# A change to a kernel

A Trainium2 kernel in Tile. Each change is traced through the code before it is run; then its result is given, and at the end why.

## The inputs

From the reference program:

~~~python
kernel_name = 'mk_macaron_d2_jaxref_r8_38b5b1'
~~~

The reference program's inputs, by name, type and shape:

~~~text
L0_attn_x: float32 [8, 256, 128]
L0_attn_w_q: float32 [128, 128]
L0_attn_w_k: float32 [128, 128]
L0_attn_w_v: float32 [128, 128]
L0_attn_w_o: float32 [128, 128]
L0_ffn_W_in: float32 [128, 128]
L0_ffn_in_norm_w: float32 [128]
L0_ffn_Wr: float32 [8, 128]
L0_ffn_expert_bias: float32 [8]
L0_ffn_Wg: float32 [8, 512, 128]
L0_ffn_Wu: float32 [8, 512, 128]
L0_ffn_Wd: float32 [8, 128, 512]
L0_ffn_enorm_w: float32 [8, 128]
L0_ffn_out_norm_w: float32 [128]
L0_ffn_W_out: float32 [128, 128]
L1_attn_W_uv: float32 [128, 256]
L1_attn_W_o: float32 [128, 128]
L1_attn_rpe_in_w: float32 [1, 32]
L1_attn_rpe_hid_w: float32 [3, 32, 32]
L1_attn_rpe_ln_g: float32 [3, 32]
L1_attn_rpe_ln_b: float32 [3, 32]
L1_attn_rpe_out_w: float32 [32, 128]
L1_attn_decay_gamma: float32 [128]
L1_ffn_W_r: float32 [128, 128]
L1_ffn_W_k: float32 [128, 128]
L1_ffn_W_v: float32 [128, 128]
L1_ffn_mu_r: float32 [128]
L1_ffn_mu_k: float32 [128]
~~~

## The kernel

This version passes the check below. Parts that the changes do not touch are left out, as marked.

~~~python
from contextlib import ExitStack
from functools import partial
import concourse.bass as bass
import concourse.tile as tile
from concourse import mybir
from concourse.bass import ts
from concourse.masks import make_identity
from concourse._compat import with_exitstack
F32 = mybir.dt.float32
AF = mybir.ActivationFunctionType
ALU = mybir.AluOpType
AX = mybir.AxisListType
PSUM = bass.MemoryType.PSUM
P = 128
B, S, D = 8, 256, 128
NCH = 4
TPC = 4
CT = TPC * P
H, HD = 16, 8
E, DFF = 8, 512
NFC = DFF // P
FEAT, LAYERS = 32, 3
RMS_EPS = 1.1920928955078125e-07
LN_EPS = 1e-05
GAMMA_LOW = 0.99
BIG = 1e30
I32 = mybir.dt.int32
NTOK = B * S
ROW = D + 1
# ... lines 30 to 37 stand in the diff
EARLY = (0, 4), (4, 4), (8, 4), (12, 4)
LATE = (0, 4), (4, 4), (8, 4), (12, 2), (14, 2)
WALL = 3 * DFF + D
NEXT = (
    "01021030210201301201023003120021021"
    "21110203301231200230013112030301131"
    "12203211210230320131222233313133203"
# ... lines 45 to 47 left out
TABLE = 2 * E + E * E + NSING * E + 2 * NT * E + NT + 3 * E
@with_exitstack
def macaron_kernel(ctx: ExitStack, tc: tile.TileContext, a: dict, out: bass.AP):
    nc = tc.nc
    const = ctx.enter_context(tc.tile_pool(name="const", bufs=1))
    resid = ctx.enter_context(tc.tile_pool(name="resid", bufs=1))
    norm = ctx.enter_context(tc.tile_pool(name="norm", bufs=2))
    small = ctx.enter_context(tc.tile_pool(name="small", bufs=4))
    xntp = ctx.enter_context(tc.tile_pool(name="xntp", bufs=4))
    banks = ctx.enter_context(ExitStack())
    psum = banks.enter_context(tc.tile_pool(name="psum", bufs=1, space=PSUM))
    turn = {"bank": 0, "pair": 0, "side": ("sa",)}
    def bank(name, tag=None):
        if tag is None or tag == "side":
            tags = ("sa", "sb", "px", "py", "pz") if tag is None else turn["side"]
            tag = tags[turn["bank"] % len(tags)]
            turn["bank"] += 1
        if tag[0] == "p":
            return bank_pair(name, tag)[:, 0, :]
        return psum.tile([P, 512], F32, tag=tag, name=name)
    def bank_pair(name, tag=None):
        if tag is None:
            tag = ("px", "py", "pz")[turn["pair"] % 3]
            turn["pair"] += 1
        return psum.tile([P, 2, 512], F32, tag=tag, name=name)
    ident = const.tile([P, P], F32, tag="ident", name="ident")
    make_identity(nc, ident)
    ln_eps = const.tile([P, 1], F32, tag="ln_eps", name="ln_eps")
    nc.gpsimd.memset(ln_eps, LN_EPS)
    mhalf = const.tile([P, 1], F32, tag="mhalf", name="mhalf")
# ... lines 78 to 83 stand in the diff
    def load_x(c):
        nc.sync.dma_start(xs[c], x_src[:, ts(c, TPC), :])
    def pack(name, widths, rows=P):
        t = const.tile([rows, sum(widths)], F32, tag=name, name=name)
        nc.sync.dma_start(t, a[name])
        cuts, o = [], 0
# ... lines 90 to 94 left out
    win, wr_t, inw, eb, tri, slot, base, order, owner, zrow, tokid = pack(
# ... lines 96 to 98 left out
    tokid = tokid.rearrange("p (t k) -> p t k", k=2).bitcast(I32)
    for c in range(1, NCH):
        load_x(c)
    ones = const.tile([P, P], F32, tag="ones", name="ones")
    nc.vector.memset(ones, 1.0)
    warm = const.tile([P, 1], F32, tag="warm", name="warm")
# ... lines 105 to 107 left out
    hss = [tc.dram_tile([HS_ROWS, ROW], F32, name=f"hs{f}") for f in range(2)]
# ... lines 109 to 128 left out
    def bc_last(ap, n):
        return ap.unsqueeze(len(ap.shape)).to_broadcast([*ap.shape, n])
# ... lines 131 to 135 left out
        nc.scalar.activation(dst, dst, AF.Sqrt, bias=eps, scale=1.0 / D)
        nc.vector.reciprocal(dst, dst)
    def both(*pieces):
        def run():
            for piece in pieces:
                piece()
        return run
    def keep_warm(out, n):
        for o in range(0, n, 4):
            m = min(4, n - o) * P
            nc.tensor.matmul(out[:, 0:m], ident, dft[:, 0, 0:m], start=True, stop=True)
    tf = const.tile([P, 4, D], F32, tag="tf", name="tf")
    filt = const.tile([P, 2, D], F32, tag="filt", name="filt")
    rpe = ctx.enter_context(tc.tile_pool(name="rpe", bufs=2))
    def filter_pieces():
        st = {}
# ... lines 152 to 157 left out
            bs = rpe.tile([P, 2, 6], F32, tag="st", name=f"rpe_st{l}")
# ... lines 159 to 167 left out
        def scaled(l):
# ... lines 169 to 174 left out
            row = [P, 2, FEAT]
# ... lines 176 to 178 left out
        def turned(name):
            src = st["hn"]
            pt = bank(f"prpe_{name}", "sa")[0:FEAT, 0:S]
            for i in range(2):
                nc.tensor.transpose(pt[:, ts(i, P)], src[:, i, :], ident)
            st["ht"] = rpe.tile([FEAT, S], F32, tag="ht", name=f"rpe_ht_{name}")
            nc.vector.tensor_copy(st["ht"], pt)
        def hidden(l):
            ph = bank(f"prh{l}", "sa")[:, 0 : 2 * FEAT].rearrange("p (i f) -> p i f", i=2)
            for i in range(2):
                nc.tensor.matmul(ph[:, i, :], st["ht"][:, ts(i, P)], rpe_hid[:, l, :], start=True, stop=True)
# ... lines 190 to 192 left out
        def last():
            pp = bank("prt", "sa")[:, 0 : 2 * D].rearrange("p (i d) -> p i d", i=2)
            for i in range(2):
                nc.tensor.matmul(pp[:, i, :], st["ht"][:, ts(i, P)], rpe_out, start=True, stop=True)
            nc.vector.tensor_copy(filt, pp)
        pieces = [first]
        for l in range(LAYERS):
            pieces += [
# ... lines 201 to 203 left out
                partial(hidden, l),
            ]
        return pieces + [partial(turned, "out"), last]
    def decay_pieces():
        st = {}
        def base_():
# ... lines 210 to 217 stand in the diff
                nc.scalar.activation(dec[:, i, :], st["lg"], AF.Exp, scale=idx_col[:, i : i + 1])
            nc.vector.tensor_mul(filt, filt, dec)
        def transform():
            pf = bank("ptf", "sb").rearrange("p (q d) -> p q d", q=4)
            for q in range(4):
                for i in range(2):
                    nc.tensor.matmul(
                        pf[:, q, :], dft[:, i, ts(q, P)], filt[:, i, :], start=(i == 0), stop=(i == 1)
                    )
            nc.vector.tensor_copy(tf, pf)
        return [base_, power, transform]
    win_r = const.tile([P, D + E], F32, tag="win_r", name="win_r")
    wmean = const.tile([P, 1], F32, tag="wmean", name="wmean")
    def fold_in():
        nc.vector.tensor_reduce(wmean, win, AX.X, ALU.add)
        nc.vector.tensor_scalar(wmean, wmean, 1.0 / D, None, ALU.mult)
        nc.vector.tensor_scalar(win, win, wmean, None, ALU.subtract)
        wrn = const.tile([P, E], F32, tag="wrn", name="wrn")
        nc.vector.tensor_scalar(wrn, wr_t, inw, None, ALU.mult)
        warm_i = bank("warm_i", "sb")
        for i in range(9):
            nc.tensor.matmul(warm_i[:, ts(i % 4, P)], ident, ident, start=True, stop=True)
        pwr = bank("pwr", "sa")[:, 0 : D + E]
# ... lines 241 to 243 left out
    wout_o = const.tile([P, D], F32, tag="wout_o", name="wout_o")
# ... lines 245 to 253 left out
    thr, upto, nth, tof, eof, tid, vals = cuts((2, E), (E, E), (NSING, E), (NT, E), (NT, E), (NT,), (3, E))
    hrows = [const.tile([P, TPC, 2, ROW], F32, tag=f"hrow{c}", name=f"hrow{c}") for c in range(NCH)]
    lsel = const.tile([P, NCH * TPC, 2], F32, tag="lsel", name="lsel")
    ahead = const.tile([P, NCH * TPC + 1, E], F32, tag="ahead", name="ahead")
    nc.vector.memset(ahead[:, 0, :], 0.0)
    def dispatch(f, i, parts, mp):
        t0, nt = parts[i]
        n = f"f{f}_{i}"
        st = {}
# ... lines 263 to 266 left out
        def turned():
            pt = bank(f"pxt_{n}", "sa")
# ... lines 269 to 305 left out
        def summed():
            ri = small.tile([P, nt], F32, tag="ri", name=f"ri_{n}")
            nc.vector.scalar_tensor_tensor(ri, st["ss"], 1.0 / D, st["z"], ALU.mult, ALU.add)
            if f == 0:
                nc.vector.tensor_copy(hrow[:, :, :, D].bitcast(I32), tokid[:, slots])
            if f == 0 or i >= len(parts) - 2:
                nc.scalar.activation(ri, ri, AF.Sqrt)
            else:
                power_of(ri, ri, mhalf.to_broadcast([P, nt]))
            st["ri"] = ri
# ... lines 316 to 318 left out
        def logits():
            st["lg"] = small.tile([P, nt, E], F32, tag="lg", name=f"lg_{n}")
            nc.vector.tensor_mul(st["lg"], st["u"][:, :, D : D + E], bc_last(st["ri"], E))
# ... lines 322 to 325 left out
        def choice(k):
            sh = [P, nt, E]
# ... lines 328 to 344 left out
        def ranked():
            sh, sh2 = [P, nt, E], [P, nt, 2, E]
# ... lines 347 to 351 left out
            nc.tensor.matmul(pr, ones, ahead[:, slots, :], start=False, stop=True)
            both = small.tile(sh2, F32, tag="both", name=f"both_{n}")
            nc.vector.tensor_mul(both, st["lg"].unsqueeze(2).to_broadcast(sh2), one)
            nc.vector.tensor_reduce(lsel[:, slots, :], both, AX.X, ALU.add)
            st["pr"], st["both"] = pr, both
        def placed():
            sh, sh2 = [P, nt, E], [P, nt, 2, E]
            one, pr, both = st["one"], st["pr"], st["both"]
            at = small.tile(sh, F32, tag="at_row", name=f"at_row_{n}")
            nc.vector.tensor_add(at, pr, base.unsqueeze(1).to_broadcast(sh))
            nc.vector.tensor_mul(both, at.unsqueeze(2).to_broadcast(sh2), one)
            pos = small.tile([P, nt, 2], F32, tag="pos", name=f"pos_{n}")
            nc.vector.tensor_reduce(pos, both, AX.X, ALU.add)
            st["posi"] = small.tile([P, nt, 2], I32, tag="posi", name=f"posi_{n}")
# ... lines 366 to 369 left out
        def rows(ts_=range(nt)):
            for t in ts_:
                if paced:
                    nc.vector.tensor_copy(st["posi"][:, t, :], st["pos"][:, t, :])
                for k in range(2):
                    ins = nc.gpsimd.indirect_dma_start(
                        out=hss[f],
                        out_offset=bass.IndirectOffsetOnAxis(ap=st["posi"][:, t, k : k + 1], axis=0),
                        in_=hrow[:, t, k, :],
                        in_offset=None,
# ... lines 380 to 385 stand in the diff
            start, places = both(summed, inverted, logits, scaled), both(ranked, placed)
            if i == 0:
                return both(turned, measured), *halves, lambda: None, start, *choices, places, rows
            return turned, *halves, measured, start, *choices, places, rows
        if i < len(parts) - 2:
            return turned, *halves, measured, summed, logits, scaled, *choices, both(ranked, placed), rows
        return turned, halves[0], measured, summed, inverted, logits, scaled, *choices, ranked, placed, rows
    def counts(f):
        pc = bank(f"pcnt_{f}", "sb")[:, 0:E]
        nc.tensor.matmul(pc, ones, ahead[:, NCH * TPC, :], start=True, stop=True)
        return pc
    def zeros(pc, mp):
        at = mp.tile([P, E], F32, tag="zat", name="zat", bufs=1)
        nc.vector.tensor_mul(at, pc, owner)
        row = mp.tile([P, 1], F32, tag="zsum", name="zsum", bufs=1)
        nc.vector.tensor_reduce(row, at, AX.X, ALU.add)
        word = mp.tile([P, 1], I32, tag="zword", name="zword", bufs=1)
        nc.vector.scalar_tensor_tensor(word, row, float(ROW), zrow, ALU.mult, ALU.add)
        ins = nc.gpsimd.indirect_dma_start(
            out=hss[0].rearrange("n w -> (n w)").unsqueeze(1),
            out_offset=bass.IndirectOffsetOnAxis(ap=word, axis=0),
            in_=blank[0],
            in_offset=None,
# ... lines 409 to 481 stand in the diff
        nc.sync.dma_start(dst, zeros_)
    def weigh_up(f, mp):
        g = mp.tile([P, NCH * TPC, 2], F32, tag="gates", name=f"gates_{f}", bufs=1)
        mx = mp.tile([P, NCH * TPC], F32, tag="gmx", name=f"gmx_{f}", bufs=1)
        nc.vector.tensor_reduce(mx, lsel, AX.X, ALU.max)
        nc.vector.tensor_sub(g, lsel, bc_last(mx, 2))
        nc.scalar.activation(g, g, AF.Exp)
        nc.vector.tensor_reduce(mx, g, AX.X, ALU.add)
# ... lines 490 to 510 stand in the diff
        def turn_rows(t):
            n, m = f"f{f}_{t}", blocks(t)
            pt = bank(f"pht_{n}", "sa")[:, 0 : m * P]
# ... lines 514 to 520 stand in the diff
            ph = (ph if m == 2 else ph[:, 0:1]).rearrange("p i (k t) -> p (i k) t", t=m * P)
            for k in range(NFC):
                nc.tensor.matmul(
                    ph[:, k, :], w[t][:, o + k * P : o + k * P + P], ht[t], start=True, stop=True
                )
            return ph
        def gate(t):
            pg = hidden(t, "pg", 0)
            sg = mp.tile([P, NFC, TT], F32, tag="sg", name=f"sg_f{f}_{t}", bufs=1)
            sg = sg[:, :, 0 : blocks(t) * P]
            nc.scalar.activation(sg, pg, AF.Silu)
            return sg
        def up(t, sg):
            pu = hidden(t, "pu", DFF)
            hg[t] = mp.tile([P, NFC, TT], F32, tag="hg", name=f"hg_f{f}_{t}", bufs=2)
            hg[t] = hg[t][:, :, 0 : blocks(t) * P]
            nc.vector.tensor_mul(hg[t], pu, sg)
        def down(t):
            n, m = f"f{f}_{t}", blocks(t)
            py = bank(f"py_{n}", "sb")[:, 0 : m * D].rearrange("p (s d) -> p s d", s=m)
            for s in range(m):
                for k in range(NFC):
                    nc.tensor.matmul(
                        py[:, s, :],
                        hg[t][:, k, ts(s, P)],
                        w[t][:, 2 * DFF + k * D : 2 * DFF + k * D + D],
# ... lines 547 to 564 stand in the diff
                    out_offset=bass.IndirectOffsetOnAxis(ap=idx[:, s : s + 1], axis=0),
                    in_=yrow[:, s, :],
                    in_offset=None,
                    bounds_check=2 * NTOK - 1,
                    oob_is_err=False,
# ... lines 570 to 575 stand in the diff
                for fetch in (fetch_rows, fetch_weights) if f else (fetch_weights, fetch_rows):
                    fetch(t)
            turn_rows(turns[0])
            for i, t in enumerate(turns):
                sg = gate(t)
                if i + 1 < n:
                    turn_rows(turns[i + 1])
                up(t, sg)
                if i < len(pieces):
                    pieces[i]()
                if i > 0:
                    down(turns[i - 1])
                if i + 3 < n:
# ... lines 589 to 598 stand in the diff
        here, own = slice(t0, t0 + nt), range(nt)
        st = {} if st is None else st
        def work_(tag, name):
            tag = {"A": "acc", "B": "at", "C": "sq"}[tag]
            return norm.tile([P, TPC, D], F32, tag=tag, name=f"{name}_{n}")
        work = work or work_
        half = half or (lambda tag, name: bank(f"{name}_{n}", "side"))
        my = {}
        def fetch():
            if "y" not in st:
                st["y"] = mp.tile([P, 2, TPC, ROW], F32, tag="y", name=f"y_{n}", bufs=4 if f else 2)
            for k in range(2):
                r = k * NTOK + c * CT + t0 * P
                src = y2[r : r + nt * P, :].rearrange("(t p) c -> p t c", p=P)
                nc.sync.dma_start(st["y"][:, k, here], src)
        def sums():
            my["cf"] = small.tile([P, 2, nt], F32, tag="cf", name=f"cf_{n}")
            y = st["y"][:, :, here, D]
            nc.vector.tensor_scalar(my["cf"], y, 1.0 / D, RMS_EPS, ALU.mult, ALU.add)
            power_of(my["cf"], my["cf"], mhalf.unsqueeze(2).to_broadcast([P, 2, nt]))
        def added():
            y, cf = st["y"][:, :, here], my["cf"]
            at = slice(c * TPC + t0, c * TPC + t0 + nt)
            nc.vector.tensor_mul(cf, cf, gates[:, at, :].rearrange("p t k -> p k t"))
            acc = work("A", "acc")
            for t in own:
                nc.scalar.activation(acc[:, t], y[:, 0, t, 0:D], AF.Copy, scale=cf[:, 0, t : t + 1])
            for t in own:
# ... lines 627 to 630 left out
        def turned():
            acc = my["acc"]
            pt = half("a", "pan")
            for t in own:
                nc.tensor.transpose(pt[:, ts(t, P)], acc[:, t, :], ident)
            my["at"] = work("B", "at").rearrange("p t d -> p (t d)")
            nc.scalar.copy(my["at"][:, 0 : nt * P], pt[:, 0 : nt * P])
            my["ss"] = small.tile([P, nt], F32, tag="ss", name=f"oss_{n}")
            sq = work("C", "osq")
            for t in own:
                nc.scalar.activation(sq[:, t], acc[:, t], AF.Square, accum_out=my["ss"][:, t : t + 1])
        def produced():
            ri = small.tile([P, nt], F32, tag="ri", name=f"ori_{n}")
            nc.vector.tensor_scalar(ri, my["ss"], 1.0 / D, RMS_EPS, ALU.mult, ALU.add)
            power_of(ri, ri, mhalf.to_broadcast([P, nt]))
            pp = half("b", "pout").rearrange("p (t d) -> p t d", t=TPC)
            for t in own:
                nc.tensor.matmul(pp[:, t, :], my["at"][:, ts(t, P)], wout_o, start=True, stop=True)
            my["ri"], my["pp"] = ri, pp
        def update():
            x = xs[c][:, here]
            for t in own:
                nc.vector.scalar_tensor_tensor(
                    x[:, t], my["pp"][:, t], my["ri"][:, t : t + 1], x[:, t], ALU.mult, ALU.add
                )
        return fetch, sums, added, turned, produced, update
    def stagger(chunks, lag):
        n = len(chunks[0])
        for s in range(lag * (len(chunks) - 1) + n):
# ... lines 660 to 673 stand in the diff
        blank.append(qks[0].rearrange("p i g s -> p (i g s)")[:, 0 : 16 * ROW])
        nc.vector.memset(blank[0], 0.0)
        vs = [hp.tile([P, TPC, H, 32], F32, tag=f"v{i}", name=f"v{i}") for i in range(2)]
        ms = [hp.tile([P, 2, H, 32], F32, tag=f"m{i}", name=f"m{i}") for i in range(2)]
        def constant_pieces():
            def lanes(t):
                tc.keep_in_program_order(nc.gpsimd.memset(t, 0.0))
                for gp in range(2):
                    col = (HD + 1) * gp + HD
                    ones_col = t[:, :, ts(gp, H // 2), col : col + 1]
                    tc.keep_in_program_order(nc.gpsimd.memset(ones_col, 1.0))
            def clear(t):
                tc.keep_in_program_order(nc.gpsimd.memset(t, 0.0))
            def ones_row(t):
                row = onehot.unsqueeze(2).to_broadcast([P, 4, CT])
                tc.keep_in_program_order(nc.gpsimd.tensor_copy(t, row))
            return (
                [partial(lanes, t) for t in vs]
# ... lines 692 to 694 left out
        def attention(mixing, leaving, filter_ends):
            scale = HD**-0.5
            with tc.tile_pool(name="at2", bufs=2, reuse_waits="tile") as a2:
                lns, normed, flat, qkc, osbs, ccs, cts, ess, tops = ({} for _ in range(9))
                def norm_sums(c, tiles=(0, TPC)):
                    t0, nt = tiles
                    st = small.tile([P, nt, 6], F32, tag="ast", name=f"ast_{c}_{t0}")
# ... lines 702 to 710 left out
                def norm_rows(c, tiles=(0, TPC)):
                    t0, nt = tiles
# ... lines 713 to 724 left out
                def turn_rows(c, tiles=(0, TPC)):
                    t0, nt = tiles
                    pt = bank(f"pxn_a_{c}_{t0}", "side")
# ... lines 728 to 732 left out
                def to_heads(c, tiles=(0, TPC), part=None):
                    t0, nt = tiles
                    m = nt * P
                    if part != 1:
                        qkc[c, t0] = a2.tile([P, 2, CT], F32, tag="qkc", name=f"qkc_{c}_{t0}")[:, :, 0:m]
# ... lines 738 to 761 left out
                def values(c, tiles=(0, TPC)):
                    t0, nt = tiles
# ... lines 764 to 770 left out
                def turn_back(b):
                    pt = bank(f"pot_{b}", "sa")
# ... lines 773 to 775 left out
                    pt = pt.rearrange("p (n e) -> p n e", e=32)
                    pt = pt[:, :, 0 : 2 * (HD + 1)].rearrange("p n (k d) -> p n k d", k=2)
# ... lines 778 to 781 left out
                def turn_heads(b):
                    pc = bank(f"pcc_{b}", "sa")[:, 0:S]
                    for i in range(2):
                        rows = ccs[b][:, ts(i, H // 2)].rearrange("p n k d -> p (n k d)")
# ... lines 786 to 812 left out
                def weights(s, jp):
                    b, g, c, col = place(s)
                    sc = bank_pair(f"ps_{s}_{jp}", "pz").rearrange("p j (i k) -> p j i k", i=2)
                    def product(i, jj):
                        r = lane(jj, jp)
                        nc.tensor.matmul(
                            sc[:, jj, i, :],
                            ks[c][r, g, col + i * P : col + (i + 1) * P],
                            tops[s][r, :],
                            start=True,
                            stop=True,
                        )
                    return sc, product
# ... lines 826 to 835 left out
                def turn_top(s):
                    b, g, c, col = place(s)
                    pt = bank_pair(f"pmt_{s}", "py")[:, 0, 0:S]
# ... lines 839 to 955 left out
                room = {}
# ... lines 957 to 994 left out
                for s in range(last + 3):
                    turn["side"] = ("sa", "pz") if s <= 1 else ("sa",)
                    new, old, older = s < last, 1 <= s <= last, 2 <= s <= last + 1
                    two = []
                    if older:
                        two.append(weights(s - 2, 1))
                    if new:
                        two.append(scores(s, 0))
                    side_by_side(*two)
                    if older:
                        power(s - 2, 1, two[0][0])
                    if old:
                        turn_top(s - 1)
                    for step in places_[s, "a"]:
                        step()
                    turn["side"] = ("sa", "pz") if s == 0 else ("sa",)
                    if new:
                        top(s, 0, two[-1][0])
                    two = []
                    if old:
                        two.append(weights(s - 1, 0))
                    if new:
                        two.append(scores(s, 1))
                    side_by_side(*two)
                    if old:
                        power(s - 1, 0, two[0][0])
                    if new:
                        top(s, 1, two[-1][0])
                    if older:
# ... lines 1024 to 1030 stand in the diff
            tc.tile_pool(name="banks", bufs=1, space=PSUM, reuse_waits="tile") as bp,
        ):
            def work(c, tag, name, shape=(P, TPC, D)):
                return wp.tile(list(shape), F32, tag=f"{tag}{c}", name=f"{name}_{c}")
            def half(c, tag, name):
                return bp.tile([P, 512], F32, tag=f"b{tag}{c}", name=f"{name}_{c}")
            def tokens(ap):
                return ap.rearrange("p (t d) -> p t d", t=TPC)
            def normed(c, n):
                st = {}
                def sums():
# ... lines 1042 to 1049 left out
                    nc.vector.tensor_scalar(rs, mv[:, :, 1], LN_EPS, None, ALU.add)
                    power_of(rs, rs, mhalf.to_broadcast([P, TPC]))
                    st["mv"], st["rs"] = mv, rs
                def rows():
                    off = small.tile([P, TPC], F32, tag="off", name=f"off_{n}_{c}")
                    nc.vector.scalar_tensor_tensor(
                        off, st["mv"][:, :, 0], -1.0, st["rs"], ALU.mult, ALU.mult
                    )
                    st["xn"] = work(c, "A", f"xn_{n}")
                    for t in range(TPC):
                        nc.scalar.activation(
# ... lines 1061 to 1063 left out
                            bias=off[:, t : t + 1],
                            scale=st["rs"][:, t : t + 1],
# ... lines 1066 to 1069 left out
                        nc.tensor.transpose(st["pt"][:, ts(t, P)], st["xn"][:, t, :], ident)
# ... lines 1071 to 1074 left out
            def channel_mix(c, n):
                st, steps = normed(c, n)
                def mixed():
                    pt = st["pt"].rearrange("p (b s) -> p b s", b=2)
# ... lines 1079 to 1107 left out
            def gated_conv(c):
                st, steps = normed(c, "g")
# ... lines 1110 to 1122 left out
                def gates():
# ... lines 1124 to 1139 left out
                def parts(part):
# ... lines 1141 to 1185 left out
            rest = [combine(1, c, gates, y2, wp, partial(work, c), partial(half, c)) for c in range(NCH)]
            for c in range(NCH):
                rest[c][0]()
            left = [
# ... lines 1190 to 1192 left out
            warm = half(NCH - 1, "b", "warm")
            keep_warm(warm, 42)
            for i, c in enumerate(map(int, NEXT)):
                next(left[c])()
                keep_warm(warm, WARM.get(i, 0))
            for c in range(NCH):
                store(c)
    def combined(f, gates, y2, gp):
        shared = {}
        units = [combine(f, 0, gates, y2, gp, tiles=(t, 2), st=shared) for t in (0, 2)]
        units += [combine(f, c, gates, y2, gp) for c in range(1, NCH)]
        for fetch, *_ in units[:3]:
            fetch()
        lists = [list(rest) for _, *rest in units]
        for after, ahead in ((1, 3), (2, 4)):
            lists[after][1] = both(lists[after][1], units[ahead][0])
        return lists
    EN = mybir.EngineType
    y2s = [tc.dram_tile([2 * NTOK, ROW], F32, name=f"y2{f}") for f in range(2)]
# ... lines 1212 to 1235 stand in the diff
    import numpy as np
    t = np.arange(S)[:, None]
    angle = np.pi * ((2 * np.arange(S)[None, :] + 1) * t % 1024) / 512.0
    dft = np.concatenate([np.cos(angle), -np.sin(angle)], axis=1)
    p = np.arange(P)[:, None]
    e = np.arange(E)
    tok = np.arange(NCH * TPC)[None, :, None] * P + p[:, :, None]
    tokid = np.concatenate([tok, tok + NTOK], axis=2).astype(np.int32).reshape(P, -1)
    i = np.arange(NSING)
    half = i % 2
    pair = np.concatenate([np.arange(NPAIR), NPAIR + i // 2])
    table = np.concatenate(
        [
            TT * e + P,
            TT * e,
# ... lines 1251 to 1253 left out
            np.tile(e, NT),
            TT * pair + P * np.concatenate([np.zeros(NPAIR), half]),
# ... lines 1256 to 1260 left out
    onehot = np.zeros((P, 1))
    onehot[HD::32] = 1.0
    return {
        "tri": p < p.T,
        "slot": np.concatenate([p, p + P], axis=1),
        "base": np.tile(REGION * e + 1, (P, 1)),
# ... lines 1267 to 1277 left out
def kernel(**inputs):
# ... lines 1279 to 1284 left out
    def heads(w):
        return w.reshape(4, 4, HD, D).transpose(3, 1, 0, 2).reshape(D, D)
    def rows(v):
# ... lines 1288 to 1359 left out
~~~

## The check

Each version is built for the chip and then run in the instruction-level simulator with its race detector on. The run must end, and the outputs must be finite and agree with the reference within bounds. A version can fail by a data race, a semaphore race, a deadlock, NaN or inf, wrong values, a read of memory that it has not written, or a refusal by the build. The simulator fills memory that was never written with NaN and refuses most reads of bytes that still belong to an earlier tile. Tile gives a tile its slot at its first write; tiles of one tag take their slots in the order in which the code first writes them, while other ready work may be reordered; a deadlock over slots is found when the kernel is built.

## Change 1, to the kernel above

~~~diff
--- before.py
+++ after.py
@@ -30,8 +30,13 @@
 TT = 256
 NPAIR, NSING = 15, 9
 NT = NPAIR + NSING
-TURNS = [0, 1, 2, 15, 3, 4, 5, 16, 6, 7, 8, 17, 9, 10, 18, 11, 12, 19, 13, 14, 20]
-MORE = [21, 22, 23]
+LEAD = 6
+LEADING = list(range(NT, NT + E))
+TURNS = (
+    [0, 1, 2, 15, 3, 4, 5, 16, 6, 7, 8, 17, 9, 10, 18, 11],
+    [0, 1, 2, 15, 3, 4, 5, 16, 6, 7, 8, 17, 9, 10, 18, 11, 12, 19, 13, 14, 20],
+)
+MORE = [12, 13, 14, 19, 20, 21, 22, 23], [21, 22, 23]
 REGION = NTOK + TT
 HS_ROWS = E * REGION + 1
 FAR = 1 << 20
@@ -78,6 +83,8 @@
     nc.gpsimd.memset(mhalf, -0.5)
     rms_eps = const.tile([P, 1], F32, tag="rms_eps", name="rms_eps")
     nc.gpsimd.memset(rms_eps, RMS_EPS)
+    half_low = const.tile([P, 1], F32, tag="half_low", name="half_low")
+    nc.gpsimd.memset(half_low, GAMMA_LOW + 0.5 * (1.0 - GAMMA_LOW))
     x_src = a["x"].rearrange("b (i p) c -> p (b i) c", p=P)
     out_dst = out.rearrange("b (i p) c -> p (b i) c", p=P)
     xs = [resid.tile([P, TPC, D], F32, tag=f"x{c}", name=f"x{c}") for c in range(NCH)]
@@ -210,8 +217,7 @@
             st["lg"] = rpe.tile([P, D], F32, tag="lg", name="lg")
             nc.scalar.activation(st["lg"], decay, AF.Tanh, scale=0.5)
             half = 0.5 * (1.0 - GAMMA_LOW)
-            nc.vector.tensor_scalar(st["lg"], st["lg"], half, GAMMA_LOW + half, ALU.mult, ALU.add)
-            nc.scalar.activation(st["lg"], st["lg"], AF.Ln)
+            nc.scalar.activation(st["lg"], st["lg"], AF.Ln, scale=half, bias=half_low)
         def power():
             dec = rpe.tile([P, 2, D], F32, tag="dec", name="dec")
             for i in range(2):
@@ -380,6 +386,8 @@
                     )
                     tc.declare_no_dep(ins.ins, group=f"hs{f}", reason="rows of their own")
                     tc.add_to_no_dep_group(f"hs{f}", ins.ins)
+                    if f == 0 and t0 + t >= LEAD:
+                        tc.declare_no_dep(ins.ins, group="lead", reason="full blocks, or not used")
                     tc.keep_in_program_order(ins)
         halves, choices = ([partial(p, i) for i in range(2)] for p in (product, choice))
         if f == 0:
@@ -409,73 +417,132 @@
         )
         tc.declare_no_dep(ins.ins, group="hs0", reason="rows of their own")
         tc.add_to_no_dep_group("hs0", ins.ins)
+        tc.declare_no_dep(ins.ins, group="lead", reason="full blocks, or not used")
         tc.keep_in_program_order(ins)
-    def table(f, pc, mp):
+    def leading(gp, mp, rows, yrows):
+        lead = {"w": {}, "hst": {}, "yrow": {}}
+        flags = gp.tile([P, 3, E], F32, tag="lflags", name="lflags", bufs=1)
+        masks = gp.tile([P, 3, E], I32, tag="lmasks", name="lmasks", bufs=1)
+        idx = gp.tile([P, E], I32, tag="lidx", name="lidx", bufs=1)
+        lead["taken"], lead["base"], lead["masks"], lead["idx"] = flags[:, 0], flags[:, 1], masks, idx
+        def weights(e):
+            lead["w"][NT + e] = mp.tile([P, WALL], F32, tag="w", name=f"w_lead_{e}", bufs=4)
+            nc.sync.dma_start(lead["w"][NT + e], a["wall"][e, :, :])
+        def flagged():
+            pc = bank("plead", "sb")[:, 0:E]
+            nc.tensor.matmul(pc, ones, ahead[:, LEAD, :], start=True, stop=True)
+            full = float(P)
+            nc.vector.scalar_tensor_tensor(flags[:, 2], pc, full, base, ALU.is_ge, ALU.mult)
+            nc.vector.tensor_scalar(masks[:, 2], flags[:, 2], 1.0, None, ALU.max)
+            nc.vector.tensor_scalar(flags[:, 0], pc, full, full, ALU.is_ge, ALU.mult)
+            nc.vector.tensor_scalar(masks[:, 0], pc, full, float(FAR - 1), ALU.is_ge, ALU.mult)
+            nc.vector.tensor_scalar(masks[:, 1], pc, full, float(FAR), ALU.is_lt, ALU.mult)
+            nc.vector.tensor_add(flags[:, 1], flags[:, 0], base)
+        def read():
+            for e in range(E):
+                row = nc.values_load(
+                    masks[0:1, 2, e : e + 1], engines=[mybir.EngineType.SP], min_val=1, max_val=HS_ROWS - TT
+                )
+                hst = rows[:, e * ROW : e * ROW + ROW].unsqueeze(1)
+                ins = nc.sync.dma_start(
+                    hst, hss[0][bass.ds(row, P), :].rearrange("(s p) c -> p s c", p=P)
+                )
+                tc.add_to_no_dep_group("lead", ins.ins)
+                lead["hst"][NT + e] = hst
+                lead["yrow"][NT + e] = yrows[:, e * ROW : e * ROW + ROW].unsqueeze(1)
+        return lead, weights, flagged, read
+    def table(f, pc, mp, lead=None, scratch=None):
         def t_(shape, name, dt=F32):
             return mp.tile(shape, dt, tag=f"tab_{name}", name=f"tab_{name}_{f}", bufs=1)
         cnt = t_([P, E], "cnt")
-        nc.vector.tensor_copy(cnt, pc)
-        sh2 = [P, 2, E, E]
-        over = t_(sh2, "over")
-        for k in range(2):
-            nc.vector.tensor_tensor(
-                over[:, k], bc_last(cnt, E), thr[:, k : k + 1, :].to_broadcast([P, E, E]), ALU.is_gt
-            )
+        over = t_([P, 2, E, E], "over")
         num = t_([P, 2, E], "num")
-        nc.vector.tensor_reduce(num, over, AX.X, ALU.add)
-        nc.vector.tensor_sub(num[:, 1], num[:, 1], num[:, 0])
-        for k in range(2):
-            nc.vector.tensor_mul(over[:, k], num[:, k : k + 1, :].to_broadcast([P, E, E]), upto)
         cum = t_([P, 2, E], "cum")
-        nc.vector.tensor_reduce(cum, over, AX.X, ALU.add)
-        sh = [P, NT, E]
+        sh, sho = [P, NT, E], [P, NSING, E]
         room = t_([P, max(NT, 3 * NSING) * E], "room")
         le = room[:, 0 : NT * E].rearrange("p (t e) -> p t e", e=E)
-        nc.vector.tensor_tensor(le, cum[:, 0:1, :].to_broadcast(sh), tof, ALU.is_le)
+        own = room[:, 0 : 3 * NSING * E].rearrange("p (i k e) -> p i k e", k=3, e=E)
         has = t_([P, 3, NT], "has")
         et, j, valid = (has[:, k, :] for k in range(3))
-        nc.vector.tensor_reduce(et, le, AX.X, ALU.add)
-        nc.vector.tensor_mul(le, le, num[:, 0:1, :].to_broadcast(sh))
-        nc.vector.tensor_reduce(j, le, AX.X, ALU.add)
-        nc.vector.scalar_tensor_tensor(j, j, -float(TT), tid, ALU.mult, ALU.add)
-        nc.vector.tensor_scalar(valid, et, float(E), None, ALU.is_lt)
-        nc.vector.tensor_mul(has[:, 0:2, :], has[:, 0:2, :], has[:, 2:3, :].to_broadcast([P, 2, NT]))
         spare = t_([P, 1], "spare")
-        nc.vector.tensor_scalar(spare, cum[:, 0, E - 1 : E], -float(NPAIR), 0.0, ALU.add, ALU.max)
-        nc.vector.scalar_tensor_tensor(
-            cum[:, 1, :], spare.to_broadcast([P, E]), 2.0, cum[:, 1, :], ALU.mult, ALU.add
-        )
         odd = t_([P, NSING, E], "odd")
-        sho = [P, NSING, E]
-        nc.vector.tensor_tensor(odd, cum[:, 1:2, :].to_broadcast(sho), nth, ALU.is_equal)
-        nc.vector.tensor_mul(odd, odd, num[:, 1:2, :].to_broadcast(sho))
-        nc.vector.tensor_scalar(vals[:, 1, :], num[:, 0, :], float(TT), None, ALU.mult)
-        own = room[:, 0 : 3 * NSING * E].rearrange("p (i k e) -> p i k e", k=3, e=E)
-        for k in range(3):
-            nc.vector.tensor_mul(own[:, :, k, :], odd, vals[:, k : k + 1, :].to_broadcast(sho))
         single = t_([P, NSING, 3], "single")
-        nc.vector.tensor_reduce(single, own, AX.X, ALU.add)
-        nc.vector.tensor_add(
-            has[:, :, NPAIR:], has[:, :, NPAIR:], single.rearrange("p i k -> p k i")
-        )
         tab = t_([P, 2, NT + 1], "tab", I32)
-        nc.vector.tensor_copy(tab[:, 1, 0:NT], et)
         row = t_([P, NT], "row")
-        nc.vector.scalar_tensor_tensor(row, et, float(REGION), j, ALU.mult, ALU.add)
-        nc.vector.tensor_scalar(tab[:, 0, 0:NT], row, 1.0, None, ALU.add)
-        nc.vector.tensor_tensor(le, bc_last(et, E), eof, ALU.is_equal)
-        nc.vector.tensor_mul(le, le, cnt.unsqueeze(1).to_broadcast(sh))
         left = t_([P, NT], "left")
-        nc.vector.tensor_reduce(left, le, AX.X, ALU.add)
-        nc.vector.tensor_mul(left, left, valid)
-        nc.vector.tensor_sub(left, left, j)
         free = t_([P, NT, 2], "free")
-        nc.vector.tensor_tensor(free, bc_last(left, 2), slot.unsqueeze(1).to_broadcast([P, NT, 2]), ALU.is_le)
         far = t_([P, 2, NT, 2], "far", I32)
-        nc.vector.tensor_scalar(far[:, 0], free, -float(FAR - 1), float(FAR - 1), ALU.mult, ALU.add)
-        nc.vector.tensor_scalar(far[:, 1], free, float(FAR), None, ALU.mult)
-        nc.vector.tensor_copy(tab[:, 0, NT:], cum[:, 1, E - 1 : E])
-        return tab, far
+        def counted():
+            if lead:
+                nc.vector.tensor_sub(cnt, pc, lead["taken"])
+            else:
+                nc.vector.tensor_copy(cnt, pc)
+            for k in range(2):
+                nc.vector.tensor_tensor(
+                    over[:, k], bc_last(cnt, E), thr[:, k : k + 1, :].to_broadcast([P, E, E]), ALU.is_gt
+                )
+            nc.vector.tensor_reduce(num, over, AX.X, ALU.add)
+            nc.vector.tensor_sub(num[:, 1], num[:, 1], num[:, 0])
+        def summed():
+            for k in range(2):
+                nc.vector.tensor_mul(over[:, k], num[:, k : k + 1, :].to_broadcast([P, E, E]), upto)
+            nc.vector.tensor_reduce(cum, over, AX.X, ALU.add)
+            nc.vector.tensor_tensor(le, cum[:, 0:1, :].to_broadcast(sh), tof, ALU.is_le)
+            nc.vector.tensor_reduce(et, le, AX.X, ALU.add)
+        def paired():
+            nc.vector.tensor_mul(le, le, num[:, 0:1, :].to_broadcast(sh))
+            nc.vector.tensor_reduce(j, le, AX.X, ALU.add)
+            nc.vector.scalar_tensor_tensor(j, j, -float(TT), tid, ALU.mult, ALU.add)
+            nc.vector.tensor_scalar(valid, et, float(E), None, ALU.is_lt)
+            nc.vector.tensor_mul(has[:, 0:2, :], has[:, 0:2, :], has[:, 2:3, :].to_broadcast([P, 2, NT]))
+        def spared():
+            nc.vector.tensor_scalar(spare, cum[:, 0, E - 1 : E], -float(NPAIR), 0.0, ALU.add, ALU.max)
+            nc.vector.scalar_tensor_tensor(
+                cum[:, 1, :], spare.to_broadcast([P, E]), 2.0, cum[:, 1, :], ALU.mult, ALU.add
+            )
+            nc.vector.tensor_tensor(odd, cum[:, 1:2, :].to_broadcast(sho), nth, ALU.is_equal)
+            nc.vector.tensor_mul(odd, odd, num[:, 1:2, :].to_broadcast(sho))
+            nc.vector.tensor_scalar(vals[:, 1, :], num[:, 0, :], float(TT), None, ALU.mult)
+        def singled():
+            for k in range(3):
+                nc.vector.tensor_mul(own[:, :, k, :], odd, vals[:, k : k + 1, :].to_broadcast(sho))
+            nc.vector.tensor_reduce(single, own, AX.X, ALU.add)
+            nc.vector.tensor_add(
+                has[:, :, NPAIR:], has[:, :, NPAIR:], single.rearrange("p i k -> p k i")
+            )
+        def named():
+            nc.vector.tensor_copy(tab[:, 1, 0:NT], et)
+            if lead:
+                at = scratch[:, 0 : NT * E].rearrange("p (t e) -> p t e", e=E)
+                nc.vector.tensor_tensor(le, bc_last(et, E), eof, ALU.is_equal)
+                nc.vector.tensor_mul(at, le, lead["base"].unsqueeze(1).to_broadcast(sh))
+                nc.vector.tensor_reduce(row, at, AX.X, ALU.add)
+                nc.vector.tensor_tensor(tab[:, 0, 0:NT], row, j, ALU.add)
+            else:
+                nc.vector.scalar_tensor_tensor(row, et, float(REGION), j, ALU.mult, ALU.add)
+                nc.vector.tensor_scalar(tab[:, 0, 0:NT], row, 1.0, None, ALU.add)
+                nc.vector.tensor_tensor(le, bc_last(et, E), eof, ALU.is_equal)
+            singles, pairs = sum(t >= NPAIR for t in TURNS[f]), sum(t < NPAIR for t in TURNS[f])
+            if lead:
+                nc.vector.tensor_scalar(spare, cum[:, 0, E - 1 : E], -float(pairs), 0.0, ALU.add, ALU.max)
+                nc.vector.scalar_tensor_tensor(
+                    tab[:, 0, NT:], cum[:, 1, E - 1 : E], -float(singles), spare, ALU.add, ALU.max
+                )
+            else:
+                nc.vector.tensor_scalar(
+                    tab[:, 0, NT:], cum[:, 1, E - 1 : E], -float(singles), 0.0, ALU.add, ALU.max
+                )
+        def bounded():
+            nc.vector.tensor_mul(le, le, cnt.unsqueeze(1).to_broadcast(sh))
+            nc.vector.tensor_reduce(left, le, AX.X, ALU.add)
+            nc.vector.tensor_mul(left, left, valid)
+            nc.vector.tensor_sub(left, left, j)
+            nc.vector.tensor_tensor(
+                free, bc_last(left, 2), slot.unsqueeze(1).to_broadcast([P, NT, 2]), ALU.is_le
+            )
+            nc.vector.tensor_scalar(far[:, 0], free, -float(FAR - 1), float(FAR - 1), ALU.mult, ALU.add)
+            nc.vector.tensor_scalar(far[:, 1], free, float(FAR), None, ALU.mult)
+        return tab, far, [counted, summed, paired, spared, singled, named, bounded]
     def clear_rows(e, zeros_):
         row = 1 + e * REGION
         dst = hss[1][row : row + NTOK, :].rearrange("(p r) w -> p (r w)", p=P)
@@ -490,21 +557,26 @@
         nc.vector.reciprocal(mx, mx)
         nc.vector.tensor_mul(g, g, bc_last(mx, 2))
         return g
-    def experts(f, tab, far, y2, mp, pieces):
+    def experts(f, tab, far, y2, mp, pieces, lead=None):
         SP = mybir.EngineType.SP
-        hst, w, ht, hg = {}, {}, {}, {}
+        ht, hg = {}, {}
+        hst, w = (lead["hst"], lead["w"]) if lead else ({}, {})
         def blocks(t):
             return 2 if t < NPAIR else 1
         def fetch_weights(t):
             n = f"f{f}_{t}"
+            if t >= NT:
+                return t in w or lead["weights"](t - NT)
             e = nc.values_load(tab[0:1, 1, t : t + 1], engines=[SP], min_val=0, max_val=E - 1)
             w[t] = mp.tile([P, WALL], F32, tag="w", name=f"w_{n}", bufs=4)
             wall = a["wall"][bass.ds(e, 1), :, :].rearrange("o p f -> p (o f)")
-            ends = (0, DFF, 2 * DFF, WALL) if f and t == TURNS[0] else (0, WALL)
+            ends = (0, DFF, 2 * DFF, WALL) if f and t == TURNS[f][0] else (0, WALL)
             for o, end in zip(ends, ends[1:]):
                 nc.sync.dma_start(w[t][:, o:end], wall[:, o:end])
         def fetch_rows(t):
             n, m = f"f{f}_{t}", blocks(t)
+            if t in hst:
+                return
             row = nc.values_load(tab[0:1, 0, t : t + 1], engines=[SP], min_val=1, max_val=HS_ROWS - TT)
             hst[t] = mp.tile([P, 2, ROW], F32, tag="hst", name=f"hst_{n}", bufs=4)[:, 0:m]
             nc.sync.dma_start(hst[t], hss[f][bass.ds(row, m * P), :].rearrange("(s p) c -> p s c", p=P))
@@ -514,7 +586,10 @@
             for s in range(m):
                 nc.tensor.transpose(pt[:, ts(s, P)], hst[t][:, s, 0:D], ident)
             ht[t] = mp.tile([P, TT], F32, tag="ht", name=f"ht_{n}", bufs=2)[:, 0 : m * P]
-            nc.vector.tensor_scalar(ht[t], pt, inw, None, ALU.mult)
+            if t >= NT:
+                nc.scalar.activation(ht[t], pt, AF.Copy, scale=inw)
+            else:
+                nc.vector.tensor_scalar(ht[t], pt, inw, None, ALU.mult)
         def hidden(t, name, o):
             m = blocks(t)
             ph = bank_pair(f"{name}_f{f}_{t}")
@@ -547,18 +622,22 @@
                         start=(k == 0),
                         stop=(k == NFC - 1),
                     )
-            yrow = mp.tile([P, 2, ROW], F32, tag="yrow", name=f"yrow_{n}", bufs=2)[:, 0:m]
+            if t < NT:
+                yrow = mp.tile([P, 2, ROW], F32, tag="yrow", name=f"yrow_{n}", bufs=2)[:, 0:m]
+                idx = mp.tile([P, 2], I32, tag="idx", name=f"idx_{n}", bufs=3)[:, 0:m]
+                keep, set_ = (far[:, k, t, 0:m] for k in range(2))
+            else:
+                e = t - NT
+                yrow, idx = lead["yrow"][t], lead["idx"][:, e : e + 1]
+                keep, set_ = (lead["masks"][:, k, e : e + 1] for k in range(2))
             sq = mp.tile([P, 2, D], F32, tag="ysq", name=f"ysq_{n}", bufs=2)
             for s in range(m):
                 nc.scalar.activation(sq[:, s], py[:, s], AF.Square, accum_out=yrow[:, s, D : D + 1])
             nc.vector.tensor_mul(
                 yrow[:, :, 0:D], py, w[t][:, 3 * DFF : WALL].unsqueeze(1).to_broadcast([P, m, D])
             )
-            idx = mp.tile([P, 2], I32, tag="idx", name=f"idx_{n}", bufs=3)[:, 0:m]
-            nc.vector.tensor_tensor(
-                idx, hst[t][:, :, D].bitcast(I32), far[:, 0, t, 0:m], ALU.bitwise_and
-            )
-            nc.vector.tensor_tensor(idx, idx, far[:, 1, t, 0:m], ALU.bitwise_or)
+            nc.vector.tensor_tensor(idx, hst[t][:, :, D].bitcast(I32), keep, ALU.bitwise_and)
+            nc.vector.tensor_tensor(idx, idx, set_, ALU.bitwise_or)
             for s in range(m):
                 ins = nc.gpsimd.indirect_dma_start(
                     out=y2,
@@ -570,6 +649,8 @@
                 )
                 tc.declare_no_dep(ins.ins, group=f"y2{f}", reason="rows of their own")
                 tc.add_to_no_dep_group(f"y2{f}", ins.ins)
+                if t >= NT:
+                    tc.keep_in_program_order(ins)
         def work(turns, pieces):
             n = len(turns)
             for t in turns[:3]:
@@ -589,10 +670,10 @@
                     fetch_rows(turns[i + 3])
                     fetch_weights(turns[i + 3])
             down(turns[-1])
-        work(TURNS, pieces)
-        used = nc.values_load(tab[0:1, 0, NT : NT + 1], min_val=0, max_val=NSING)
-        with tc.If(used > len(TURNS) - NPAIR):
-            work(MORE, [])
+        work((LEADING if lead else []) + TURNS[f], pieces)
+        used = nc.values_load(tab[0:1, 0, NT : NT + 1], min_val=0, max_val=NT)
+        with tc.If(used > 0):
+            work(MORE[f], [])
     def combine(f, c, gates, y2, mp, work=None, half=None, tiles=(0, TPC), st=None):
         t0, nt = tiles
         n = f"f{f}_{c}_{t0}"
@@ -660,14 +741,41 @@
             for c, stages in enumerate(chunks):
                 if 0 <= s - lag * c < n:
                     stages[s - lag * c]()
-    def run_experts(f, pc, y2, gp, pieces):
-        with tc.tile_pool(name=f"moe{f}", bufs=2, reuse_waits="tile") as mp:
-            tab, far = table(f, pc or counts(f), gp)
-            if f:
-                keep_warm(bank("warm_t", "pz"), 34)
-            gates = weigh_up(f, gp) if f else None
-            experts(f, tab, far, y2, mp, pieces)
-        return gates or weigh_up(f, gp)
+    def first_experts(parts, gp, pieces, heads_):
+        with tc.tile_pool(name="moe0", bufs=2, reuse_waits="tile") as mp:
+            flat = [t.rearrange("p t h d -> p (t h d)") for t in heads_]
+            lead, lead["weights"], flagged, read = leading(gp, mp, *flat)
+            for e in range(4):
+                lead["weights"](e)
+            found = {}
+            def counted():
+                found["pc"] = counts(0)
+                zeros(found["pc"], gp)
+            i = LEAD // TPC
+            parts[i][-2] = both(parts[i][-2], flagged)
+            rows = parts[i][-1]
+            parts[i][-1] = both(
+                partial(rows, range(LEAD % TPC)), read, partial(rows, range(LEAD % TPC, TPC))
+            )
+            decays = decay_pieces()
+            parts[-1][4] = both(parts[-1][4], decays[0])
+            parts[-1][-1] = both(counted, parts[-1][-1])
+            stagger(parts, 4)
+            tab, far, steps = table(0, found["pc"], gp, lead, flat[0][:, E * ROW :])
+            steps[0]()
+            steps = [*steps[1:5], both(*steps[5:7])]
+            steps += [lambda: None] * (E - len(steps))
+            experts(0, tab, far, y2s[0], mp, steps + pieces, lead)
+        return weigh_up(0, gp), decays[1:]
+    def second_experts(gp):
+        with tc.tile_pool(name="moe1", bufs=2, reuse_waits="tile") as mp:
+            tab, far, steps = table(1, counts(1), gp)
+            for step in steps:
+                step()
+            keep_warm(bank("warm_t", "pz"), 34)
+            gates = weigh_up(1, gp)
+            experts(1, tab, far, y2s[1], mp, [])
+        return gates
     def heads(hp):
         qks = [hp.tile([P, 2, 4, CT], F32, tag=f"qk{i}", name=f"qk{i}") for i in range(2)]
         qs, ks = [t[:, 0] for t in qks], [t[:, 1] for t in qks]
@@ -1024,7 +1132,7 @@
                         average(s - 2)
                     for step in places_[s, "b"]:
                         step()
-        return constant_pieces, attention
+        return constant_pieces, attention, vs
     def tail(gates, y2):
         with (
             tc.tile_pool(name="work", bufs=1, reuse_waits="tile") as wp,
@@ -1212,24 +1320,16 @@
     with tc.manual_schedule(engines={EN.PE, EN.DVE, EN.Activation, EN.SP}):
         with tc.tile_pool(name="rows0", bufs=2) as gp:
             with tc.tile_pool(name="heads", bufs=1, reuse_waits="tile") as hp:
-                constant_pieces, attention = heads(hp)
+                constant_pieces, attention, vs = heads(hp)
                 fold_in()
                 parts = [[*dispatch(0, i, EARLY, gp)] for i in range(len(EARLY))]
-                found = {}
-                def counted():
-                    found["pc"] = counts(0)
-                    zeros(found["pc"], gp)
-                parts[-1][-1] = both(counted, parts[-1][-1])
-                stagger(parts, 4)
-                decays = decay_pieces()
-                decays[0]()
                 early = filter_pieces()
                 idle = [fold_out, fold_mu, *constant_pieces()]
                 idle += [lambda: None] * (len(early) - len(idle))
-                gates = run_experts(0, found["pc"], y2s[0], gp, [both(*two) for two in zip(early, idle)])
+                gates, decays = first_experts(parts, gp, [both(*two) for two in zip(early, idle)], vs)
                 mixed = combined(0, gates, y2s[0], gp)
-                attention(mixed, [dispatch(1, i, LATE, gp) for i in range(len(LATE))], decays[1:])
-            gates = run_experts(1, None, y2s[1], gp, [])
+                attention(mixed, [dispatch(1, i, LATE, gp) for i in range(len(LATE))], decays)
+            gates = second_experts(gp)
             banks.close()
             tail(gates, y2s[1])
 def _constants():
~~~

### Trace

1. Hunks in order.
- Constants: `LEAD = 6`, `LEADING` = 24..31, per-layer `TURNS` and `MORE`.
- `half_low` [P,1]; `base_` folds the affine step into the `Ln` activation.
- `rows`: scatters of tiles 6 and up declare no dependency on group "lead"; `zeros` does too.
- `leading`: `lflags`, `lmasks`, `lidx`; bank "sb" for `plead`; tag "w"; the storage of `vs`.
- `table`: same tags, cut into seven steps, with a count and base shift for the lead.
- `experts`: leading turns use `lead["hst"]`, `lead["yrow"]`, `lead["masks"]`.
- `used` becomes an overflow count tested against 0.
- `run_experts` becomes `first_experts` and `second_experts`; `heads` also returns `vs`.

2. Does `activation(..., AF.Ln, scale=half, bias=half_low)` keep its value? half is 0.005 and the memset writes 0.99 + 0.005. ScalarE computes func(scale*in + bias), so the argument is the old one. The moved `decays[0]` starts with `rpe.tile`, and its printed lines take no bank. `st["lg"]` is read by `power`, which still runs in attention.

3. Where do the replaced stages fall? A non-first EARLY part is `turned, *halves, measured, start, *choices, places, rows`, nine entries. So [4] is `start`, [-2] is `places`, [-1] is `rows`. `LEAD // TPC` = 1, and part 1 holds tiles 4..7. Its last stage becomes rows(0..1), `read`, rows(2..3), that is tiles 4, 5, read, 6, 7. Parts 2 and 3 reach rows 4 and 8 stages later.

4. Does `ahead[:, 6, :]` hold tiles 0..5 when `flagged` runs? `ahead[:, 0, :]` is zero, and `ranked` multiplies `ahead[:, slots, :]` as the prefix for each tile. Part 1's own `ranked`, inside `places`, already needs index 6. Its writer is in left-out lines, but that existing matmul precedes `flagged`. "plead" in "sb" follows `placed`, whose `tensor_add(at, pr, base...)` has consumed `pr`.

5. Is the leading block really full? A position is base plus the count so far, so with pc at least 128 the rows base..base+127 come only from tiles 0..5. Those scatters are not in "lead" and precede `read`, so the read keeps its dependency on them. Tiles 6 and later write at base+128 or above for such experts, and `zeros` writes after the final count. The removed ordering covers disjoint bytes there.

6. What of an expert below 128? `flags[:, 2]` is 0, the max gives row 1, and the load reads rows 1..128 of expert 0. Those are full if expert 0 is full. If expert 0 has fewer than 128, the read meets unwritten rows and races later scatters. Six tiles give 768*2 = 1536 choices, a mean of 192 per expert. A fall to 127 for expert 0 is a third off the mean. The router inputs are not printed; this stays a data-dependent risk. An unused block's `idx` becomes (id AND 0) OR `FAR`, which the bound 2*NTOK-1 drops.

7. Sizes: a `vs` tile holds 4*16*32 = 2048 floats per partition. Eight rows of 129 take 1032, leaving 1016 for scratch; `at` needs 24*8 = 192. The largest base is 7*2304+1 = 16129, below `HS_ROWS - TT` = 18177. Each `hst` is [P,1,129], matching m = 1, and `keep`, `set_`, `idx` are [P,1] int32 like the one-block `far` slices.

8. When is `vs` reclaimed? `steps` has summed, paired, spared, singled, named+bounded, then three empties: eight. `idle` starts at i=8 with `fold_out`, i=9 `fold_mu`, i=10 `lanes(v0)`, i=11 `lanes(v1)`. `down(turns[7])` runs at i=8, so every use of leading rows and yrows is traced before the memsets. Tile tracks the WAR of the GpSimd memset of v1 against the DMA completion of the lead scatters, which read yrows there. The memset covers the whole tile, so no leftover remains.

9. Is `tab` written before its first load? Turn 8 (t=0) is fetched at i=5; named and bounded run at i=4. The first leading turns use only `masks`. This closes.

10. Weight slots: four of tag "w" are taken by e=0..3. At i=0, turn 27 is already in `w`. At i=1, `down(turns[0])` comes before `weights(4)`, so slot 0's last reader precedes its refill. At i=5, w[0] takes slot 0 again after `down(turns[4])`. No cycle on SP: the row loads wait on DVE flags and on GpSimd scatters, neither of which needs a later SP instruction.

11. Table arithmetic: cnt = pc - taken; the start row is base + taken + j. Take 500 rows: cnt = 372, and whatever `thr` gives, blocks cover offsets from 128 onward. `left` uses the reduced count with the same j, so masks agree. An unused entry has et=0, j=0 and reads base[0]+taken[0], up to rows 129..384. `blank` is 16 rows per partition, 2048 in all, 256 per expert; with a count of 128 the zeros reach row 384. `named` recomputes `le` after `own` overwrote `room`, and `bounded` then uses it.

12. Coverage: TURNS[0] has pairs 0..11 and singles 15..18, which is 12 and 4; MORE[0] adds 12..14 and 19..23. All 24 entries appear. `used` is max(singles-4, max(pairs-12, 0)), positive exactly when MORE is needed. Rounded need is at most 39 blocks = 15*2+9, and leads only lower it. For layer 1, singles-6 above 0 equals the old test.

13. PSUM "sb": `pcnt_0` is made in the last stage, read by `zeros` and by `steps[0]`; the next use is `down` later. `turn_rows` on ScalarE uses `AF.Copy` with `scale=inw`, a PSUM source to SBUF, legal for that engine.

14. Do the filter pieces all run? There are 24 turns and 8 steps, leaving 16 places. Printed pieces are first, `hidden` plus those on the three left-out lines per layer, and two at the end; at one piece per line that is 1+12+2 = 15. It fits.

15. Name checks: `lead, lead["weights"], ... =` binds left to right, so the dict exists. `heads` returns three and three are unpacked; `decays[1:]` reaches attention once.

16. Weighing: no certain fault. The riskiest new access is the early read of `hss[0]`. For full experts it is closed by `t0 + t >= LEAD`, which leaves tiles 0..5 ordered before it. What remains is expert 0 having under 128 rows, and how the builder combines two no-dependency groups on one instruction. The forecast is a pass.

Verdict before the run: it passes the check (chance of passing: 81 in 100).

### Result

The version passed the check.

## Why change 1 passed

A near version produced NaN or inf:

~~~text
NonfiniteError: hs0_102 has 129 nan elements, 0.78125%
~~~

From that version to this one:

~~~diff
--- before.py
+++ after.py
@@ -422,5 +422,5 @@
     def leading(gp, mp, rows, yrows):
         lead = {"w": {}, "hst": {}, "yrow": {}}
-        flags = gp.tile([P, 2, E], F32, tag="lflags", name="lflags", bufs=1)
+        flags = gp.tile([P, 3, E], F32, tag="lflags", name="lflags", bufs=1)
         masks = gp.tile([P, 3, E], I32, tag="lmasks", name="lmasks", bufs=1)
         idx = gp.tile([P, E], I32, tag="lidx", name="lidx", bufs=1)
@@ -433,5 +433,6 @@
             nc.tensor.matmul(pc, ones, ahead[:, LEAD, :], start=True, stop=True)
             full = float(P)
-            nc.vector.scalar_tensor_tensor(masks[:, 2], pc, full, base, ALU.is_ge, ALU.mult)
+            nc.vector.scalar_tensor_tensor(flags[:, 2], pc, full, base, ALU.is_ge, ALU.mult)
+            nc.vector.tensor_scalar(masks[:, 2], flags[:, 2], 1.0, None, ALU.max)
             nc.vector.tensor_scalar(flags[:, 0], pc, full, full, ALU.is_ge, ALU.mult)
             nc.vector.tensor_scalar(masks[:, 0], pc, full, float(FAR - 1), ALU.is_ge, ALU.mult)
@@ -441,5 +442,5 @@
             for e in range(E):
                 row = nc.values_load(
-                    masks[0:1, 2, e : e + 1], engines=[mybir.EngineType.SP], min_val=0, max_val=HS_ROWS - TT
+                    masks[0:1, 2, e : e + 1], engines=[mybir.EngineType.SP], min_val=1, max_val=HS_ROWS - TT
                 )
                 hst = rows[:, e * ROW : e * ROW + ROW].unsqueeze(1)
~~~

The riskiest access is the early load in `read`, for an expert whose count over the first six tiles is below 128. Its result is not wanted, but the load runs anyway, so its address must hold written rows. The code sets regions at `REGION * e + 1`, so no expert's region includes row 0 of `hss[0]`.

The near version multiplied the flag by `base` straight into `masks[:, 2]`, with `min_val=0`. A block that was not full therefore loaded rows 0..127. The message counts 129 NaN elements, which is one row of `ROW` = 129, and 0.78125% is 1/128 of the block. That fits row 0 alone being unwritten; the message does not name the row.

`nc.vector.tensor_scalar(masks[:, 2], flags[:, 2], 1.0, None, ALU.max)` lifts the address to row 1, so the load covers rows 1..128 of expert 0, and these were finite in the passing run. The unwanted output is dropped because `idx` becomes `FAR`, above `2 * NTOK - 1`. For full blocks, `t0 + t >= LEAD` leaves the scatters of tiles 0..5 ordered before the load, and later scatters write at base+128 or higher.

The rule that a load must find written bytes comes from the checker's NaN fill and the message.

On a chip. No chip run of this version is shown, and a pass in the simulator leaves that open.

The trace in hindsight. The forecast was right. Steps 5 and 6 decided it: full blocks touch disjoint rows, and a block that is not full loads from row 1 with its output dropped. Step 6 quoted the max but did not say that row 0 is never written, and step 16 named only `t0 + t >= LEAD` as the closing line, so the clamp's role was half seen. The near run makes it likely that some expert really falls below 128 in six tiles. The pass indicates that rows 1..128 were written for these inputs and that the two no-dependency groups on one scatter raised no race report. An expert 0 below 128 is not run. Step 4 (the writer of `ahead`), step 11 (the coverage of `zeros`) and step 14 (three pieces per layer) leaned partly on left-out lines.

To carry over. When a block is loaded speculatively and masked only at its output, check the address used in the unwanted case: every row it reads must already be written, here row 1 and not the unused row 0.
